# A change to a kernel

A Trainium2 kernel in raw Bass. Each change is traced through the code before it is run; then its result is given, and at the end why.

## The inputs

From the reference program:

~~~python
kernel_name = 'mk_sandwich_d1_jaxref_r8_8ca1ba'
_drawn_inputs = setup_inputs
def setup_inputs(seed: int=0):
    np.random.seed(seed)
    _w = jnp.asarray
    def _L0_attn_setup():
        import jax, jax.numpy as jnp
        import numpy as np
        key = jax.random.key(seed)
        k1, k2, k3, k4 = jax.random.split(key, 4)
        B, S, D_in, D_state, D_out = (8, 256, 128, 128, 128)
        x = jax.random.normal(k1, (B, S, D_in), dtype=jnp.float32)
        A = jax.random.uniform(k2, (D_state,), dtype=jnp.float32) * 0.1
        B_w = jax.random.uniform(k3, (D_state, D_in), dtype=jnp.float32, minval=-0.01, maxval=0.01)
        bound = 1.0 / np.sqrt(D_state)
        kw, kb = jax.random.split(k4)
        Wo = jax.random.uniform(kw, (D_out, D_state), dtype=jnp.float32, minval=-bound, maxval=bound)
        bo = jax.random.uniform(kb, (D_out,), dtype=jnp.float32, minval=-bound, maxval=bound)
        return {'x': x, 'A': A, 'B_w': B_w, 'Wo': Wo, 'bo': bo}
    _L0_attn_in = _L0_attn_setup()
    def _L0_ffn_setup():
        import jax, jax.numpy as jnp
        import numpy as np
        B, S, H = (2, 256, 128)
        E, I, K = (8, 512, 2)
        def _moe_forward(x, gate_w, wg, wu, wd):
            b, s, h = x.shape
            x_flat = x.reshape(-1, h)
            logits = x_flat @ gate_w.T
            top_v, top_i = jax.lax.top_k(logits, K)
            probs = jax.nn.softmax(top_v.astype(jnp.float32), axis=-1).astype(logits.dtype)
            one_hot = jax.nn.one_hot(top_i, E, dtype=probs.dtype)
            combine = jnp.einsum('tk,tke->et', probs, one_hot)
            def body(acc, ws):
                wge, wue, wde, we = ws
                hidden = jax.nn.silu(x_flat @ wge.T) * (x_flat @ wue.T)
                return (acc + we[:, None] * (hidden @ wde.T), None)
            out, _ = jax.lax.scan(body, jnp.zeros_like(x_flat), (wg, wu, wd, combine))
            return out.reshape(b, s, h)
        key = jax.random.key(seed)
        ks = jax.random.split(key, 5)
        scale_h = 1.0 / np.sqrt(H)
        scale_i = 1.0 / np.sqrt(I)
        x = jax.random.normal(ks[0], (B, S, H), dtype=jnp.float32)
        gate_w = jax.random.normal(ks[1], (E, H), dtype=jnp.float32) * scale_h
        wg = jax.random.normal(ks[2], (E, I, H), dtype=jnp.float32) * scale_h
        wu = jax.random.normal(ks[3], (E, I, H), dtype=jnp.float32) * scale_h
        wd = jax.random.normal(ks[4], (E, H, I), dtype=jnp.float32) * scale_i
        return {'x': x, 'gate_w': gate_w, 'wg': wg, 'wu': wu, 'wd': wd}
    _L0_ffn_in = _L0_ffn_setup()
    _d = {'L0_attn_x': _L0_attn_in['x'], 'L0_attn_A': _L0_attn_in['A'], 'L0_attn_B_w': _L0_attn_in['B_w'], 'L0_attn_Wo': _L0_attn_in['Wo'], 'L0_attn_bo': _L0_attn_in['bo'], 'L0_ffn_gate_w': _L0_ffn_in['gate_w'], 'L0_ffn_wg': _L0_ffn_in['wg'], 'L0_ffn_wu': _L0_ffn_in['wu'], 'L0_ffn_wd': _L0_ffn_in['wd']}
    _x0 = _d['L0_attn_x']
    _d['L0_attn_x'] = jax.random.normal(jax.random.fold_in(jax.random.key(seed), 1), (32, 256, 128), dtype=_x0.dtype)
    del _x0
    return _d
def setup_inputs(seed=0):
    import zlib
    import numpy as np
    out = dict(_drawn_inputs(seed))
    spreads = {}
    factors = {}
    for name, (base, spread) in spreads.items():
        noise = np.random.default_rng([zlib.crc32(name.encode()), seed]).standard_normal(out[name].shape)
        drawn = base * np.exp(spread * noise) if base else spread * noise
        out[name] = jnp.asarray(drawn.astype(out[name].dtype))
    for name, factor in factors.items():
        out[name] = (out[name] * factor).astype(out[name].dtype)
    return out
~~~

## The kernel

This version passes the check below. Parts that the changes do not touch are left out, as marked.

~~~python
from contextlib import ExitStack
import concourse.bass as bass
from concourse import mybir
F32 = mybir.dt.float32
F32R = mybir.dt.float32r
BF16 = mybir.dt.bfloat16
I32 = mybir.dt.int32
U32 = mybir.dt.uint32
ALU = mybir.AluOpType
ACT = mybir.ActivationFunctionType
AX = mybir.AxisListType
P = 128
EPS = 1e-5
def wait_for(eng, sem, value):
# ... lines 15 to 25 stand in the diff
        step(1, 1)
        lo = 2
    if lo < hi:
        with eng.Fori(lo // 2, hi // 2) as i:
            step(2 * i, 0)
            step(2 * i + 1, 1)
def build(nc, x, A, B_w, Wo, bo, gate_w, w_gate, w_up, w_down, out):
    NB, S, D = x.shape
    E, I, _ = w_gate.shape
    TPT = P // NB
    NT = S // TPT
    GT = 4
    NG = NT // GT
    NCH = 4
    GPC = NG // NCH
    IC = I // P
    NTOK = NT * P
# ... lines 43 to 48 stand in the diff
    x_sorted = nc.dram_tensor("x_sorted", [ROWS, D], F32, kind="Internal").ap()
    y_listed = nc.dram_tensor("y_listed", [MT * P, D], F32, kind="Internal").ap()
    ctx = ExitStack()
    with ctx:
        def sb(name, shape, dt=F32):
            return ctx.enter_context(nc.sbuf_tensor(name, shape, dt))
        def sem(name):
            return ctx.enter_context(nc.semaphore(name))
        ps = ctx.enter_context(nc.psum_tensor("ps", [P, 8, 512], F32))
        X = sb("X", [P, NT, D])
        H = sb("H", [P, NT, P])
# ... lines 60 to 64 left out
        ones_bf = sb("ones_bf", [P, P], BF16)
        ones_f = sb("ones_f", [P, P])
        below_f = sb("below_f", [E, E])
# ... lines 68 to 74 stand in the diff
        a_col = sb("a_col", [P, 1])
# ... lines 76 to 86 stand in the diff
        xeT_hi, xeT_lo = sb("xeT_hi", [P, 2, P], F32R), sb("xeT_lo", [P, 2, P], F32R)
        y_out = sb("y_out", [P, 2, D])
        xe = wstage[:, 0, :].rearrange("p (b d) -> p b d", b=XB)
        u_step = ps[:, 7, :]
        st = sb("st", [P, 2, GT, 6])
        mv = sb("mv", [P, 2, GT, 2])
        ve = sb("ve", [P, 2, GT])
        rs = sb("rs", [P, 2, GT])
# ... lines 95 to 108 left out
        pos = sb("pos", [P, 2, NT], I32)
        pos_w = sb("pos_w", [P, 2, 2, GT], I32)
        margin = sb("margin", [P, NT])
# ... lines 112 to 124 stand in the diff
        w_in = (w_in0, w_in1)
        pool_k, const_ok = sem("pool_k"), sem("const_ok")
        prep_t, prep_c = sem("prep_t"), sem("prep_c")
        w_t, w_hi_ok, w_lo_ok = sem("w_t"), sem("w_hi_ok"), sem("w_lo_ok")
        ln1_st, ln1_mv, ln1_ve, ln1_rs, ln1_x = (sem("ln1_" + n) for n in ("st", "mv", "ve", "rs", "x"))
        ln1_t, ln1_xT, bx_mm, bx_ok = sem("ln1_t"), sem("ln1_xT"), sem("bx_mm"), sem("bx_ok")
        u_ok, h_ok = sem("u_ok"), sem("h_ok")
        hs_ok, o_mm, o_st, o_mv, o_ve, o_rs, o_nm, o_n, x1_ok = (
            sem("o_" + n) for n in ("hs", "mm", "st", "mv", "ve", "rs", "nm", "n", "x1"))
        l2_st, l2_mv, l2_ve, l2_rs, l2_x, l2_t, l2_xT = (
            sem("l2_" + n) for n in ("st", "mv", "ve", "rs", "x", "t", "xT"))
# ... lines 136 to 158 stand in the diff
        def wg_parts(e):
            return [w[:, bass.ds(e * I, I)].rearrange("p (k i) -> p k i", k=IC) for w in (wg_hi, wg_lo)]
        def wu_parts(e):
            return [w[:, bass.ds(e * I, I)].rearrange("p (k i) -> p k i", k=IC) for w in (wu_hi, wu_lo)]
# ... lines 163 to 167 left out
        def _(sp):
            for c in range(NCH):
                for s in range(TPT):
                    sp.dma_start(X[s * NB:(s + 1) * NB, c * (NT // NCH):(c + 1) * (NT // NCH), :],
                                 x[:, c * (S // NCH) + s:(c + 1) * (S // NCH):TPT, :]).then_inc(x_in[c], 16)
                if c == 0:
                    sp.dma_start(small_w[:, 0, :], B_w).then_inc(small_in, 16)
                    sp.dma_start(small_w[:, 1, :], Wo).then_inc(small_in, 16)
# ... lines 176 to 181 stand in the diff
                    wait_for(sp, w_t, n - 1)
                    if which < 2:
                        src = w[bass.ds(e, 1), :, :].rearrange("a (k p) d -> p (a k) d", p=P)
                    else:
                        src = w[bass.ds(e, 1), :, :].rearrange("a d (k i) -> d (a k) i", i=P)
                    sp.dma_start(tiles4(wstage, u), src).then_inc(w_in[u], 16)
# ... lines 188 to 193 left out
            sp.wait_ge(w_t, NW)
            sp.wait_ge(tiles_ok, 1)
            sp.wait_ge(tailed, 16 * E)
            sp.wait_ge(fill_ok, 16 * E)
# ... lines 198 to 210 stand in the diff
                for b in range(XB):
                    load_rows(XB * i + b, b)
                    store_rows(XB * i + b - XB, b % 2)
            for b in range(XB):
                store_rows(MT - XB + b, b % 2)
            def store_out(g, u):
                sp.wait_ge(f_ok, g + 1)
                for s in range(TPT):
                    dst = out.rearrange("b (g t s) d -> g s b t d", t=GT, s=TPT)
                    sp.dma_start(dst[bass.ds(g, 1), s].rearrange("a b t d -> (a b) t d"),
                                 tiles4(tmp, u)[s * NB:(s + 1) * NB]).then_inc(out_ok[u], 16)
            in_pairs(sp, 0, NG, store_out)
            for u in range(2):
                sp.wait_ge(out_ok[u], 16 * TPT * NG // 2)
        @block.gpsimd
        def _(pool):
            pool.memset(ident[:], 0.0).then_inc(pool_k, 1)
            pool.memset(below[:], 0.0).then_inc(pool_k, 1)
            pool.memset(below_f[:], 0.0).then_inc(pool_k, 1)
            pool.memset(ones_bf[:], 1.0).then_inc(const_ok, 1)
# ... lines 231 to 236 stand in the diff
                               pattern=[[-1, P]], channel_multiplier=1).then_inc(const_ok, 1)
            pool.affine_select(out=below[:], in_=below[:], compare_op=ALU.is_ge, fill=1.0, base=0,
                               pattern=[[-1, P]], channel_multiplier=1).then_inc(const_ok, 1)
            pool.affine_select(out=below_f[:], in_=below_f[:], compare_op=ALU.is_ge, fill=1.0, base=0,
                               pattern=[[-1, E]], channel_multiplier=1).then_inc(const_ok, 1)
            iota = dict(allow_small_or_imprecise_dtypes=True)
            pool.iota(expert_id[:], [[0, GT], [1, E]], base=0, channel_multiplier=0, **iota).then_inc(const_ok, 1)
            pool.iota(expert_row[:], [[0, GT], [CAP, E]], base=0, channel_multiplier=0, **iota).then_inc(const_ok, 1)
            pool.iota(tile_no[:], [[1, MT]], base=0, channel_multiplier=0, **iota).then_inc(const_ok, 1)
# ... lines 246 to 252 stand in the diff
                def step(g, u):
                    pool.wait_ge(ready, g + 1)
                    pool.tensor_tensor(rs_[:, u, :], ve_[:, u, :], half[:], ALU.pow).then_inc(done, 1)
                return step
            in_pairs(pool, 0, NG, power(ve, rs, ln1_ve, ln1_rs))
            def route(g, u):
                pool.wait_ge(o_ve, g + 1)
                pool.tensor_tensor(rs[:, u, :], ve[:, u, :], half[:], ALU.pow).then_inc(o_rs, 1)
                pool.wait_ge(o_n, GT * g + GT)
                pool.tensor_tensor(X[:, bass.ds(GT * g, GT), :], X[:, bass.ds(GT * g, GT), :],
                                   tiles4(tmp, u), ALU.add).then_inc(x1_ok, 1)
# ... lines 264 to 266 left out
                pool.tensor_copy(pos[:, :, bass.ds(GT * g, GT)], pos_w[:, u, :, :]).then_inc(pos_kept, 1)
                for k in range(GT):
                    for c in range(2):
                        pool.indirect_dma_start(
                            out=x_sorted, out_offset=bass.IndirectOffsetOnAxis(
                                ap=pos_w[:, u, c, k:k + 1], axis=0),
                            in_=xh2[:, u, k * P:(k + 1) * P], in_offset=None,
                            bounds_check=ROWS - 1, oob_is_err=False).then_inc(scat[u], 16)
            in_pairs(pool, 0, NG, route)
            pool.wait_ge(tail_ok, 1)
            for e in range(E):
# ... lines 278 to 306 stand in the diff
            pe.transpose(ps[:, 0, 2 * P:2 * P + E], gate_in[:], ident[0:E, 0:E]).then_inc(prep_t, 1)
            pe.wait_ge(prep_c, 4)
            def bx_group(g, u):
# ... lines 310 to 316 left out
                pe.matmul(ps[:, 2 + u, :], BwT[:], tmp[:, u, :], start=True, stop=True).then_inc(bx_mm, 1)
# ... lines 318 to 329 left out
            def attend(g, u):
# ... lines 331 to 357 left out
                for k in range(GT - 1):
                    last = pe.matmul(rk[:, k + 1:GT, :], ones_bf[:],
                                     mem[:, u, k:k + 1, :].broadcast_to([P, GT - 1 - k, E]),
                                     start=False, stop=k == GT - 2)
                last.then_inc(rk_mm, 1)
            in_pairs(pe, 0, NG, attend)
            pe.wait_ge(ms_ok, NG)
# ... lines 365 to 376 stand in the diff
            def t_x(n, b, i):
                pe.wait_ge(xe_in[b], 16 * i + 16)
# ... lines 379 to 386 stand in the diff
                wait_for(pe, hid_ok, n - 1)
                for b, hi, lo in ((0, wg_hi, wg_lo), (2, wu_hi, wu_lo)):
                    acc = ps[:, b + u, :]
                    pe.matmul(acc, xeT_hi[:, u, :], hi[:, bass.ds(e * I, I)], start=True, stop=False)
                    pe.matmul(acc, xeT_hi[:, u, :], lo[:, bass.ds(e * I, I)], start=False, stop=False)
                    last = pe.matmul(acc, xeT_lo[:, u, :], hi[:, bass.ds(e * I, I)], start=False, stop=True)
                last.then_inc(gu_mm, 1)
# ... lines 394 to 400 left out
            def down(n, u, e):
                pe.wait_ge(hT_hi_ok, n + 1)
                pe.wait_ge(hT_lo_ok, n + 1)
                wait_for(pe, y_ok, n)
                for k in range(IC):
                    h, l = hT_hi[:, u, k * P:(k + 1) * P], hT_lo[:, u, k * P:(k + 1) * P]
                    pe.matmul(ps[:, 7, 0:2 * D], h, wd[:, bass.ds((e * IC + k) * 2 * D, 2 * D)],
                              start=k == 0, stop=False, skip_group_check=True)
# ... lines 409 to 438 stand in the diff
            act.activation(decay[:], a_col[:], ACT.Exp, scale=-1.0).then_inc(prep_c, 1)
            def bx_group(g, u):
                act.wait_ge(ln1_t, g + 1)
                wait_for(act, bx_mm, g - 1)
                act.copy(tmp[:, u, :], ps[:, u, :]).then_inc(ln1_xT, 1)
                act.wait_ge(bx_mm, g + 1)
                act.copy(H[:, bass.ds(GT * g, GT), :], tiles4(ps, 2 + u)).then_inc(bx_ok, 1)
            in_pairs(act, 0, NG, bx_group)
            for which, parts in enumerate((wg_parts, wu_parts, wd_parts)):
                def high(e, u, which=which, parts=parts):
                    act.wait_ge(w_t, which * E + e + 1)
                    act.copy(parts(e)[0], tiles4(ps, 4 + u)).then_inc(w_hi_ok, 1)
# ... lines 451 to 458 left out
            def attend(g, u):
# ... lines 460 to 464 left out
                for k in range(GT):
                    act.activation(tmp[:, u, k * P:(k + 1) * P], ps[:, 4 + u, k * P:(k + 1) * P], ACT.Identity,
                                   bias=nmr[:, u, k:k + 1], scale=rs[:, u, k:k + 1]).then_inc(o_n, 1)
# ... lines 468 to 494 left out
            with act.Fori(2, MT // 2) as i:
                for u in range(2):
                    n = 2 * i + u
                    xe_high(n, u)
                    hT_high(n - 2, u)
# ... lines 500 to 505 stand in the diff
            dve.tensor_scalar(a_col[:], a_col[:], 10.0, None, ALU.min).then_inc(prep_c, 1)
            dve.wait_ge(prep_t, 1)
            dve.tensor_copy(BwT[:], ps[:, 0, 0:P]).then_inc(prep_c, 1)
            dve.tensor_copy(WoT[:], ps[:, 0, P:2 * P]).then_inc(prep_c, 1)
            dve.tensor_copy(gateT[:], ps[:, 0, 2 * P:2 * P + E]).then_inc(prep_c, 1)
# ... lines 511 to 517 stand in the diff
                dve.tensor_scalar(ve_[:, u, :], mv_[:, u, :, 1], EPS, None, ALU.add).then_inc(s_ve, 1)
            def ln1(g, u):
                wait_for(dve, ln1_rs, g - 1)
                stats(lambda k: X[:, bass.ds(GT * g + k, 1), :], g, st, mv, ve, u, ln1_st, ln1_mv, ln1_ve)
                dve.wait_ge(ln1_rs, g + 1)
                wait_for(dve, ln1_t, g - 1)
                for k in range(GT):
                    dve.tensor_scalar(xT[:, u, k * P:(k + 1) * P], X[:, bass.ds(GT * g + k, 1), :],
                                      mv[:, u, k, 0:1], rs[:, u, k:k + 1],
                                      ALU.subtract, ALU.mult).then_inc(ln1_x, 1)
            for c in range(NCH):
                dve.wait_ge(x_in[c], 16 * TPT)
# ... lines 530 to 551 left out
            def attend(g, u):
# ... lines 553 to 555 left out
                dve.scalar_tensor_tensor(out=nmr[:, u, :], in0=mv[:, u, :, 0], scalar=-1.0, in1=rs[:, u, :],
                                         op0=ALU.mult, op1=ALU.mult).then_inc(o_nm, 1)
# ... lines 558 to 562 left out
                for k in range(GT):
                    dve.tensor_scalar(xh2[:, u, k * P:(k + 1) * P], X[:, bass.ds(GT * g + k, 1), :],
                                      mv2[:, u, k, 0:1], rs2[:, u, k:k + 1],
                                      ALU.subtract, ALU.mult).then_inc(l2_x, 1)
# ... lines 567 to 576 stand in the diff
                                  ALU.subtract).then_inc(mx_ok, 1)
                dve.wait_ge(mi_ok, GT * g + GT)
# ... lines 579 to 583 left out
                dve.tensor_tensor(mem[:, u, :, :], oh[:, u, 0, :, :], oh[:, u, 1, :, :], ALU.add).then_inc(mem_ok, 1)
                dve.wait_ge(mem_ok, g + 1)
                dve.tensor_reduce(gsum[:, u, :], mem[:, u, :, :].rearrange("p k e -> p e k"), AX.X,
                                  ALU.add).then_inc(gs_ok, 1)
# ... lines 588 to 590 left out
                dve.tensor_tensor(msum[:, u, :], gsum[:, u, :], msum[:, 1 - u, :], ALU.add).then_inc(ms_ok, 1)
                dve.wait_ge(rk_mm, g + 1)
                dve.tensor_tensor(rank[:, u, :, :], ps[:, 6 + u, 0:GT * E].rearrange("p (k e) -> p k e", k=GT),
                                  expert_row[:], ALU.add).then_inc(rk_ok, 1)
                dve.wait_ge(rk_ok, g + 1)
                for c in range(2):
                    dve.tensor_tensor(sel[:, u, c, :, :], oh[:, u, c, :, :], rank[:, u, :, :],
                                      ALU.mult).then_inc(sel_ok, 1)
                dve.wait_ge(sel_ok, 2 * g + 2)
# ... lines 600 to 666 stand in the diff
                dve.tensor_tensor(xeT_lo[:, u, :], ps[:, 6, 0:P], xeT_hi[:, u, :].bitcast(F32),
                                  ALU.subtract).then_inc(xe_lo, 1)
            def hidden(n, u):
                dve.wait_ge(silu_ok, n + 1)
                wait_for(dve, hT_t, n - 1)
                dve.tensor_tensor(hid[:, u, :], tmp[:, u, :], ps[:, 2 + u, :], ALU.mult).then_inc(hid_ok, 1)
            def hT_low(n, u):
                dve.wait_ge(hT_hi_ok, n + 1)
                wait_for(dve, y_mm, n - 1)
                dve.tensor_tensor(hT_lo[:, u, :], ps[:, 4 + u, :], hT_hi[:, u, :].bitcast(F32),
                                  ALU.subtract).then_inc(hT_lo_ok, 1)
# ... lines 678 to 700 left out
            hT_low(MT - 2, 0)
            y_copy(MT - 3, 1, MT // 2 - 2)
# ... lines 703 to 732 stand in the diff
            in_pairs(dve, 0, NG, finish)
_INS = ['L0_attn_x', 'L0_attn_A', 'L0_attn_B_w', 'L0_attn_Wo', 'L0_attn_bo', 'L0_ffn_gate_w',
# ... lines 735 to 752 left out
~~~

## The check

Each version is built for the chip and then run in the instruction-level simulator with its race detector on. The run must end, and the outputs must be finite and agree with the reference within bounds. A version can fail by a data race, a semaphore race, a deadlock, NaN or inf, wrong values, a read of memory that it has not written, or a refusal by the build. The simulator fills memory that was never written with NaN and refuses most reads of bytes that still belong to an earlier tile.

## Change 1, to the kernel above

~~~diff
--- before.py
+++ after.py
@@ -15,11 +15,14 @@
     if isinstance(value, int) and value <= 0:
         return
     eng.wait_ge(sem, value)
-def wait_apart(eng, settled, sem, value):
-    if not isinstance(value, int):
-        eng.lower_val(value)
+def wait_apart(eng, settled, *waits):
+    waits = [w for w in waits if not isinstance(w[1], int) or w[1] > 0]
+    for _, value in waits:
+        if not isinstance(value, int):
+            eng.lower_val(value)
     eng.wait_ge(settled, 1)
-    eng.wait_ge(sem, value)
+    for sem, value in waits:
+        eng.wait_ge(sem, value)
 def in_pairs(eng, lo, hi, step):
     if lo == 0:
         step(0, 0)
@@ -43,6 +46,7 @@
     CAP = NTOK + P
     MT = 2 * NTOK // P + E
     XB = 4
+    TPE = CAP // P
     SPARE = E * CAP
     ROWS = SPARE + E * P
     assert D == P and NB * TPT == P and NG % 2 == 0 and MT % XB == 0 and XB % 2 == 0 and I == GT * P
@@ -68,7 +72,8 @@
         half = sb("half", [P, GT])
         expert_id = sb("expert_id", [P, GT, E])
         expert_row = sb("expert_row", [P, GT, E])
-        tile_no = sb("tile_no", [E, MT])
+        tile_no = sb("tile_no", [P, MT])
+        eighths = sb("eighths", [1, MT // XB, XB])
         ecol = sb("ecol", [E, 2])
         tail_row = sb("tail_row", [P, E])
         decay = sb("decay", [P, 1])
@@ -76,11 +81,11 @@
         bo_row = sb("bo_row", [1, D])
         BwT, WoT = sb("BwT", [P, P]), sb("WoT", [P, P])
         gateT = sb("gateT", [P, E])
-        small_w = sb("small_w", [P, 2, P])
         gate_in = sb("gate_in", [E, P])
         wstage = sb("wstage", [P, 2, 512])
         xT = sb("xT", [P, 2, 512])
         tmp = sb("tmp", [P, 2, 512])
+        small_w = tmp[:, 1, 0:2 * P].rearrange("p (a i) -> p a i", a=2)
         xh2 = sb("xh2", [P, 2, 512])
         hid = sb("hid", [P, 2, 512])
         hT_hi, hT_lo = sb("hT_hi", [P, 2, 512], F32R), sb("hT_lo", [P, 2, 512], F32R)
@@ -112,13 +117,26 @@
         th = sb("th", [P, NT])
         prob = sb("prob", [P, 2, NT])
         tail = sb("tail", [P, E], I32)
-        cnt = sb("cnt", [E, 8])
-        cnt_i = sb("cnt_i", [E, 2], I32)
-        tb = sb("tb", [E, 4, MT])
-        tiles = sb("tiles", [1, 2, MT], I32)
+        tiles_of = sb("tiles_of", [P, E])
+        tiles_e = sb("tiles_e", [E, 1])
+        tiles_i = sb("tiles_i", [E, 1], I32)
+        level = sb("level", [E, TPE])
+        level_at = sb("level_at", [TPE, 1])
+        total = sb("total", [1, 3])
+        la, lb, lc, ld = (hid[0:n, h // 2, MT * (h % 2):MT * (h % 2) + MT] for h, n in enumerate((TPE, E, E, 1)))
+        rows = sb("rows", [1, MT], I32)
+        experts = sb("experts", [1, MT // XB], I32)
+        pk = sb("pk", [1, 2, MT // XB])
+        place_i = sb("place_i", [P, 2 * NT], I32)
+        place_t, place_e, place_n = (sb("place_" + n, [P, 2 * NT]) for n in ("t", "e", "n"))
+        pos_y = sb("pos_y", [P, 2, NT], I32)
+        last_i = sb("last_i", [P, NG], I32)
+        ratio = sb("ratio", [P, NT])
+        fst = sb("fst", [P, 2, GT, 6])
+        fmv = sb("fmv", [P, NT, 2])
+        fa, fb, fv = sb("fa", [P, NT]), sb("fb", [P, NT]), sb("fv", [P, NT])
+        halves = sb("halves", [P, NT])
         tail_i = sb("tail_i", [P, E], I32)
-        shift = sb("shift", [P, E])
-        pos_f, pos_y, pos_t = sb("pos_f", [P, 2 * NT]), sb("pos_y", [P, 2 * NT]), sb("pos_t", [P, 2 * NT])
         zero = sb("zero", [P, D])
         x_in = [sem(f"x_in{c}") for c in range(NCH)]
         small_in, w_in0, w_in1 = sem("small_in"), sem("w_in0"), sem("w_in1")
@@ -136,23 +154,26 @@
         lg_mm, lg_ok, mx_ok, mi_ok, oh_ok, mem_ok, gs_ok, ms_ok = (
             sem(n) for n in ("lg_mm", "lg_ok", "mx_ok", "mi_ok", "oh_ok", "mem_ok", "gs_ok", "ms_ok"))
         rk_mm, rk_ok, sel_ok, pos_ok = (sem(n) for n in ("rk_mm", "rk_ok", "sel_ok", "pos_ok"))
+        y_zero = sem("y_zero")
         pos_kept, pos_back = sem("pos_kept"), sem("pos_back")
         scat = [sem("scat0"), sem("scat1")]
-        yp, tl, ypos_ok = sem("yp"), sem("tl"), sem("ypos_ok")
+        tl, pl, wide = sem("tl"), sem("pl"), sem("wide")
         fill_ok = sem("fill_ok")
-        c_mm, c_ok, t_ok = sem("c_mm"), sem("c_ok"), sem("t_ok")
-        tiles_mm, tiles_ok, tail_ok, tailed = sem("tiles_mm"), sem("tiles_ok"), sem("tail_ok"), sem("tailed")
+        c_mm, l_ok = sem("c_mm"), sem("l_ok")
+        l_mm, tiles_ok, tail_ok, tailed = sem("l_mm"), sem("tiles_ok"), sem("tail_ok"), sem("tailed")
         xe_in = [sem(f"xe_in{b}") for b in range(XB)]
         xe_t, xe_hi, xe_lo = sem("xe_t"), sem("xe_hi"), sem("xe_lo")
         gu_mm, silu_ok, hid_ok, hT_t, hT_hi_ok, hT_lo_ok = (
             sem(n) for n in ("gu_mm", "silu_ok", "hid_ok", "hT_t", "hT_hi_ok", "hT_lo_ok"))
         y_mm, y_ok = sem("y_mm"), sem("y_ok")
         y_st = [sem("y_st0"), sem("y_st1")]
-        th_ok, pr_ok = sem("th_ok"), sem("pr_ok")
+        th_ok, pr_r, pr_ok = sem("th_ok"), sem("pr_r"), sem("pr_ok")
         gath = [sem("gath0"), sem("gath1")]
-        f_a, f_b, f_st, f_mv, f_ve, f_rs, f_n, f_ok = (
-            sem("f_" + n) for n in ("a", "b", "st", "mv", "ve", "rs", "n", "ok"))
+        f_kept = sem("f_kept")
+        mix_a, mixed = sem("mix_a"), sem("mixed")
+        f_st, f_mv, f_s, f_rs, f_n, f_ok = (sem("f_" + n) for n in ("st", "mv", "s", "rs", "n", "ok"))
         out_ok = [sem("out_ok0"), sem("out_ok1")]
+        CONSTANTS = 15 + XB
         NW = 3 * E
         def tiles4(buf, u):
             return buf[:, u, :].rearrange("p (k d) -> p k d", k=GT)
@@ -176,6 +197,11 @@
                     sp.dma_start(gate_in[:], gate_w).then_inc(small_in, 16)
                     sp.dma_start(bo_row[:], bo.rearrange("(a d) -> a d", a=1)).then_inc(small_in, 16)
                     sp.dma_start(a_col[:], A.rearrange("(d a) -> d a", a=1)).then_inc(small_in, 16)
+            sp.wait_ge(const_ok, CONSTANTS)
+            for k in range(MT // E):
+                sp.dma_start(y_listed[k * E * P:(k + 1) * E * P, :].rearrange("(a p) d -> p a d", p=P),
+                             zero[:].rearrange("p (a d) -> p a d", a=1).broadcast_to([P, E, D])
+                             ).then_inc(y_zero, 16)
             for which, w in enumerate((w_gate, w_up, w_down)):
                 def load(e, u, which=which, w=w):
                     n = which * E + e
@@ -198,13 +224,14 @@
             for u in range(2):
                 sp.wait_ge(scat[u], 16 * 2 * GT * NG // 2)
             def rows_of(n):
-                return sp.value_load(tiles[0:1, 0, bass.ds(n, 1)], min_val=0, max_val=ROWS - P)
+                return sp.value_load(rows[0:1, bass.ds(n, 1)], min_val=0, max_val=ROWS - P)
             def load_rows(n, b):
                 wait_for(sp, xe_t, n - XB + 1)
                 sp.dma_start(xe[:, b, :], x_sorted[bass.ds(rows_of(n), P), :]).then_inc(xe_in[b], 16)
             def store_rows(n, u):
                 sp.wait_ge(y_ok, n + 1)
                 sp.dma_start(y_listed[bass.ds(n * P, P), :], y_out[:, u, :]).then_inc(y_st[u], 16)
+            sp.wait_ge(y_zero, 16 * (MT // E))
             for b in range(XB):
                 load_rows(b, b)
             with sp.Fori(1, MT // XB) as i:
@@ -231,6 +258,7 @@
             pool.memset(ones_f[:], 1.0).then_inc(const_ok, 1)
             pool.memset(half[:], -0.5).then_inc(const_ok, 1)
             pool.memset(zero[:], 0.0).then_inc(const_ok, 1)
+            pool.memset(halves[:], -0.5).then_inc(const_ok, 1)
             pool.memset(msum[:], 0.0).then_inc(const_ok, 1)
             pool.wait_ge(pool_k, 3)
             pool.affine_select(out=ident[:], in_=ident[:], compare_op=ALU.not_equal, fill=1.0, base=0,
@@ -246,7 +274,9 @@
             pool.iota(ecol[:, 0:1], [[0, 1]], base=0, channel_multiplier=1, **iota).then_inc(const_ok, 1)
             pool.iota(ecol[:, 1:2], [[0, 1]], base=0, channel_multiplier=CAP, **iota).then_inc(const_ok, 1)
             pool.iota(tail_row[:], [[CAP, E]], base=0, channel_multiplier=1, **iota).then_inc(const_ok, 1)
-            pool.wait_ge(const_ok, 14)
+            for b in range(XB):
+                pool.memset(eighths[:, :, b], 8.0 ** b).then_inc(const_ok, 1)
+            pool.wait_ge(const_ok, CONSTANTS)
             for k in range(E):
                 pool.dma_start(x_sorted[SPARE + k * P:SPARE + (k + 1) * P, :], zero[:]).then_inc(fill_ok, 16)
             def power(ve_, rs_, ready, done):
@@ -278,29 +308,83 @@
                 pool.indirect_dma_start(
                     out=x_sorted, out_offset=bass.IndirectOffsetOnAxis(ap=tail[:, e:e + 1], axis=0),
                     in_=zero[:], in_offset=None, bounds_check=ROWS - 1, oob_is_err=False).then_inc(tailed, 16)
+            steps = [0]
+            def chained(ins):
+                steps[0] += 1
+                ins.then_inc(pl, 1)
+                pool.wait_ge(pl, steps[0])
+            va, vb = xT[:, 0, 0:2 * NT], xT[:, 0, 2 * NT:4 * NT]
+            flat = pos[:].rearrange("p c t -> p (c t)")
+            pool.wait_ge(pos_kept, NG)
             for u in range(2):
-                pool.wait_ge(y_st[u], 16 * MT // 2)
                 pool.wait_ge(scat[u], 16 * 2 * GT * NG // 2)
-            pool.wait_ge(ypos_ok, 1)
+            pool.wait_ge(wide, 1)
+            chained(pool.tensor_scalar(place_i[:], flat, 1.0 / P, (P - 1) / (2.0 * P), ALU.mult, ALU.subtract))
+            chained(pool.tensor_copy(place_t[:], place_i[:]))
+            chained(pool.memset(place_e[:], 0.0))
+            for e in range(1, E):
+                chained(pool.tensor_scalar(va, place_t[:], float(e * TPE), None, ALU.is_ge))
+                chained(pool.tensor_tensor(place_e[:], place_e[:], va, ALU.add))
+            chained(pool.tensor_scalar(va, place_e[:], float(TPE), None, ALU.mult))
+            chained(pool.tensor_tensor(vb, place_t[:], va, ALU.subtract))
+            chained(pool.memset(place_n[:], 0.0))
+            for e in range(E):
+                chained(pool.tensor_scalar(va, place_e[:], float(e), None, ALU.is_gt))
+                chained(pool.tensor_tensor(va, va, vb, ALU.add))
+                chained(pool.tensor_scalar(va, va, tiles_of[:, e:e + 1], None, ALU.min))
+                chained(pool.tensor_tensor(place_n[:], place_n[:], va, ALU.add))
+            chained(pool.partition_all_reduce(place_e[:], place_n[:], P, bass.bass_isa.ReduceOp.max))
+            width = 2 * NT
+            while width > NG:
+                if width == 2 * NT:
+                    one, two = place_e[:, 0:NT], place_e[:, NT:2 * NT]
+                else:
+                    one, two = (place_e[:, 0:width].rearrange("p (n h) -> p n h", h=2)[:, :, h] for h in range(2))
+                width //= 2
+                chained(pool.tensor_tensor(va[:, 0:width], two, one, ALU.subtract))
+                chained(pool.tensor_scalar(va[:, 0:width], va[:, 0:width], 0.0, None, ALU.max))
+                chained(pool.tensor_tensor(vb[:, 0:width], va[:, 0:width], one, ALU.add))
+                chained(pool.tensor_copy(place_e[:, 0:width], vb[:, 0:width]))
+            chained(pool.tensor_scalar(last_i[:], place_e[:, 0:NG], 0.5, 0.25, ALU.mult, ALU.subtract))
+            chained(pool.tensor_tensor(place_n[:], place_n[:], place_t[:], ALU.subtract))
+            chained(pool.tensor_scalar(place_n[:], place_n[:], float(P), None, ALU.mult))
+            chained(pool.tensor_copy(place_i[:], place_n[:]))
+            chained(pool.tensor_tensor(pos_y[:].rearrange("p c t -> p (c t)"), place_i[:], flat, ALU.add))
+            pool.wait_ge(pr_ok, 3)
             def gather(g, u):
-                wait_for(pool, f_b, GT * (g - 1))
-                if not isinstance(g, int):
-                    pool.wait_ge(gath[u], 8 * 2 * GT * (g - u))
-                pool.tensor_copy(pos_w[:, u, :, :], pos[:, :, bass.ds(GT * g, GT)]).then_inc(pos_back, 1)
-                wait_apart(pool, const_ok, pos_back, g + 1)
-                for k in range(GT):
-                    for c, buf in enumerate((xh2, hid)):
+                half_last = pool.value_load(last_i[0:1, bass.ds(g, 1)], min_val=0, max_val=MT // 2 - 1)
+                wait_apart(pool, const_ok, (y_st[0], half_last * 16 + 16), (y_st[1], half_last * 16 + 16),
+                           (gath[u], 0 if isinstance(g, int) else 8 * 2 * GT * (g - u)), (mixed, g - 1))
+                pool.tensor_copy(pos_w[:, u, :, :], pos_y[:, :, bass.ds(GT * g, GT)]).then_inc(pos_back, 1)
+                wait_apart(pool, const_ok, (pos_back, g + 1))
+                for k in range(GT):
+                    for c, buf in enumerate((xh2, xT)):
                         pool.indirect_dma_start(
                             out=buf[:, u, k * P:(k + 1) * P], out_offset=None, in_=y_listed,
-                            in_offset=bass.IndirectOffsetOnAxis(
-                                ap=pos_w[:, u, c, k:k + 1], axis=0),
+                            in_offset=bass.IndirectOffsetOnAxis(ap=pos_w[:, u, c, k:k + 1], axis=0),
                             bounds_check=MT * P - 1, oob_is_err=False).then_inc(gath[u], 16)
-                pool.wait_ge(f_ve, g + 1)
-                pool.tensor_tensor(rs[:, u, :], ve[:, u, :], half[:], ALU.pow).then_inc(f_rs, 1)
-            in_pairs(pool, 0, NG, gather)
+            def mix(g, u):
+                pool.wait_ge(gath[u], 16 * 2 * GT if isinstance(g, int) else 8 * 2 * GT * (g - u) + 16 * 2 * GT)
+                pool.tensor_tensor(tiles4(xT, u), tiles4(xT, u),
+                                   ratio[:, bass.ds(GT * g, GT)].rearrange("p (k a) -> p k a", a=1)
+                                   .broadcast_to([P, GT, D]), ALU.mult).then_inc(mix_a, 1)
+                pool.wait_ge(mix_a, g + 1)
+                pool.tensor_tensor(H[:, bass.ds(GT * g, GT), :], tiles4(xT, u), tiles4(xh2, u),
+                                   ALU.add).then_inc(mixed, 1)
+            gather(0, 0)
+            gather(1, 1)
+            mix(0, 0)
+            with pool.Fori(1, NG // 2) as i:
+                gather(2 * i, 0)
+                mix(2 * i - 1, 1)
+                gather(2 * i + 1, 1)
+                mix(2 * i, 0)
+            mix(NG - 1, 1)
+            pool.wait_ge(f_s, 3)
+            pool.tensor_tensor(fv[:], fv[:], halves[:], ALU.pow).then_inc(f_rs, 1)
         @block.tensor
         def _(pe):
-            pe.wait_ge(const_ok, 14)
+            pe.wait_ge(const_ok, CONSTANTS)
             pe.wait_ge(small_in, 16 * 5)
             pe.transpose(ps[:, 0, 0:P], small_w[:, 0, :], ident[:])
             pe.transpose(ps[:, 0, P:2 * P], small_w[:, 1, :], ident[:])
@@ -365,12 +449,16 @@
             pe.wait_ge(rk_ok, NG)
             pe.matmul(ps[0:E, 0, 0:1], msum[:, 1, :], ones_bf[:, 0:1], start=True, stop=True)
             pe.matmul(ps[:, 0, E:2 * E], ones_bf[:], msum[:, 1, :], start=True, stop=True).then_inc(c_mm, 1)
-            pe.wait_ge(c_ok, 1)
-            pe.matmul(ps[0:E, 1, 0:1], below_f[:], cnt[:, 1:2], start=True, stop=True)
-            pe.matmul(ps[0:E, 1, 1:2], ones_f[0:E, 0:E], cnt[:, 1:2], start=True, stop=True).then_inc(c_mm, 1)
-            pe.wait_ge(t_ok, 1)
-            pe.matmul(ps[0:1, 2, 0:MT], ones_f[0:E, 0:1], tb[:, 2, :], start=True, stop=True)
-            pe.matmul(ps[0:1, 3, 0:MT], ones_f[0:E, 0:1], tb[:, 3, :], start=True, stop=True).then_inc(tiles_mm, 1)
+            pe.wait_ge(l_ok, 2)
+            pe.matmul(ps[0:TPE, 1, 0:1], level[:], ones_f[0:E, 0:1], start=True, stop=True)
+            pe.matmul(ps[0:1, 1, 2:3], ones_f[0:E, 0:1], tiles_e[:], start=True, stop=True).then_inc(l_mm, 1)
+            pe.wait_ge(l_ok, 3)
+            pe.matmul(ps[0:E, 2, 0:MT], ones_f[0:TPE, 0:E], la[:], start=True, stop=True).then_inc(l_mm, 1)
+            pe.wait_ge(l_ok, 5)
+            pe.matmul(ps[0:E, 3, 0:MT], ones_f[0:E, 0:E], lb[:], start=True, stop=False)
+            pe.matmul(ps[0:E, 3, 0:MT], below_f[:], lc[:], start=False, stop=True).then_inc(l_mm, 1)
+            pe.wait_ge(l_ok, 6)
+            pe.matmul(ps[0:1, 1, 4:4 + MT], ones_f[0:E, 0:1], la[0:E, :], start=True, stop=True).then_inc(l_mm, 1)
             pe.wait_ge(tiles_ok, 1)
             pe.wait_ge(w_lo_ok, NW)
             pe.wait_ge(w_hi_ok, NW)
@@ -379,8 +467,10 @@
                 wait_for(pe, xe_hi, n)
                 wait_for(pe, xe_lo, n)
                 pe.transpose(ps[:, 6, 0:P], xe[:, b, :], ident[:]).then_inc(xe_t, 1)
-            def expert_of(n):
-                return pe.value_load(tiles[0:1, 1, bass.ds(n, 1)], min_val=0, max_val=E - 1)
+            def experts_of(i):
+                packed = pe.value_load(experts[0:1, bass.ds(i, 1)], min_val=0, max_val=E ** (2 * XB - 1) - 1)
+                return [(packed // E ** j) % E for j in range(2 * XB - 1)]
+            assert E == 8
             def gate_up(n, u, e):
                 pe.wait_ge(xe_hi, n + 1)
                 pe.wait_ge(xe_lo, n + 1)
@@ -409,30 +499,32 @@
                     last = pe.matmul(ps[:, 7, 0:D], l, wd[:, bass.ds((e * IC + k) * 2 * D, D)],
                                      start=False, stop=k == IC - 1, skip_group_check=True)
                 last.then_inc(y_mm, 1)
+            first = experts_of(0)
             t_x(0, 0, 0)
-            gate_up(0, 0, expert_of(0))
+            gate_up(0, 0, first[3])
             t_x(1, 1, 0)
-            gate_up(1, 1, expert_of(1))
+            gate_up(1, 1, first[4])
             t_x(2, 2, 0)
             t_h(0, 0)
-            gate_up(2, 0, expert_of(2))
+            gate_up(2, 0, first[5])
             t_x(3, 3, 0)
             t_h(1, 1)
-            down(0, 0, expert_of(0))
-            gate_up(3, 1, expert_of(3))
+            down(0, 0, first[3])
+            gate_up(3, 1, first[6])
             with pe.Fori(1, MT // XB) as i:
+                listed = experts_of(i)
                 for b in range(XB):
                     n = XB * i + b
-                    now, before = expert_of(n), expert_of(n - 3)
                     t_x(n, b, i)
                     t_h(n - 2, b % 2)
-                    down(n - 3, 1 - b % 2, before)
-                    gate_up(n, b % 2, now)
+                    down(n - 3, 1 - b % 2, listed[b])
+                    gate_up(n, b % 2, listed[b + 3])
+            final = experts_of(MT // XB - 1)
             t_h(MT - 2, 0)
-            down(MT - 3, 1, expert_of(MT - 3))
+            down(MT - 3, 1, final[4])
             t_h(MT - 1, 1)
-            down(MT - 2, 0, expert_of(MT - 2))
-            down(MT - 1, 1, expert_of(MT - 1))
+            down(MT - 2, 0, final[5])
+            down(MT - 1, 1, final[6])
         @block.scalar
         def _(act):
             act.wait_ge(prep_c, 4)
@@ -500,6 +592,15 @@
                     silu(n, u)
             hT_high(MT - 2, 0)
             hT_high(MT - 1, 1)
+            act.wait_ge(f_s, 5)
+            def finish(g, u):
+                if not isinstance(g, int):
+                    act.wait_ge(out_ok[u], 8 * TPT * (g - u))
+                for k in range(GT):
+                    act.activation(tmp[:, u, k * P:(k + 1) * P], H[:, bass.ds(GT * g + k, 1), :], ACT.Identity,
+                                   bias=fb[:, bass.ds(GT * g + k, 1)],
+                                   scale=fa[:, bass.ds(GT * g + k, 1)]).then_inc(f_n, 1)
+            in_pairs(act, 0, NG, finish)
         @block.vector
         def _(dve):
             dve.wait_ge(small_in, 16 * 5)
@@ -511,7 +612,7 @@
             def stats(src, g, st_, mv_, ve_, u, s_st, s_mv, s_ve):
                 for k in range(GT):
                     dve.bn_stats(st_[:, u, k, :], src(k)).then_inc(s_st, 1)
-                wait_apart(dve, const_ok, s_st, GT * g + GT)
+                wait_apart(dve, const_ok, (s_st, GT * g + GT))
                 for k in range(GT):
                     dve.bn_aggr(mv_[:, u, k, :], st_[:, u, k, :]).then_inc(s_mv, 1)
                 dve.wait_ge(s_mv, GT * g + GT)
@@ -567,10 +668,10 @@
                 dve.wait_ge(lg_mm, g + 1)
                 dve.tensor_copy(lg[:, u, :, :], ps[:, 2 + u, 0:GT * E].rearrange("p (k e) -> p k e", k=GT)
                                 ).then_inc(lg_ok, 1)
-                wait_apart(dve, const_ok, lg_ok, g + 1)
+                wait_apart(dve, const_ok, (lg_ok, g + 1))
                 for k in range(GT):
                     dve.max(out=mx[:, u, k, :], in_=lg[:, u, k, :]).then_inc(mx_ok, 1)
-                wait_apart(dve, const_ok, mx_ok, (GT + 1) * g + GT)
+                wait_apart(dve, const_ok, (mx_ok, (GT + 1) * g + GT))
                 for k in range(GT):
                     dve.max_index(mi[:, u, k, :], mx[:, u, k, :], lg[:, u, k, :]).then_inc(mi_ok, 1)
                 dve.tensor_tensor(margin[:, bass.ds(GT * g, GT)], mx[:, u, :, 0], mx[:, u, :, 1],
@@ -600,67 +701,58 @@
                 wait_for(dve, pos_kept, g - 1)
                 with nc.allow_low_precision(reason="whole numbers below 2^24"):
                     dve.tensor_reduce(pos_w[:, u, :, :], sel[:, u, :, :, :], AX.X, ALU.add).then_inc(pos_ok, 1)
-            dve.wait_ge(const_ok, 14)
+            dve.wait_ge(const_ok, CONSTANTS)
             in_pairs(dve, 0, NG, attend)
+            steps = [0]
+            def chained(ins):
+                steps[0] += 1
+                ins.then_inc(tl, 1)
+                dve.wait_ge(tl, steps[0])
             dve.wait_ge(c_mm, 1)
-            cs = sem("cs")
-            dve.tensor_scalar(cnt_i[:, 0:1], ps[0:E, 0, 0:1], float(P - 1), None, ALU.add).then_inc(cs, 1)
             dve.tensor_tensor(tail[:], ps[:, 0, E:2 * E], tail_row[:], ALU.add).then_inc(tail_ok, 1)
-            dve.tensor_scalar(tail_i[:], ps[:, 0, E:2 * E], float(P - 1), None, ALU.add).then_inc(tl, 1)
-            dve.wait_ge(tl, 1)
-            dve.tensor_single_scalar(tail_i[:], tail_i[:], 7, ALU.arith_shift_right).then_inc(tl, 1)
-            dve.wait_ge(tl, 2)
-            dve.tensor_scalar(shift[:], tail_i[:], float(P), -float(CAP), ALU.mult, ALU.add).then_inc(tl, 1)
-            dve.wait_ge(cs, 1)
-            dve.tensor_single_scalar(cnt_i[:, 1:2], cnt_i[:, 0:1], 7, ALU.arith_shift_right).then_inc(cs, 1)
-            dve.wait_ge(cs, 2)
-            dve.tensor_copy(cnt[:, 1:2], cnt_i[:, 1:2]).then_inc(c_ok, 1)
-            dve.wait_ge(c_ok, 1)
-            dve.wait_ge(c_mm, 2)
-            dve.tensor_copy(cnt[:, 2:3], ps[0:E, 1, 0:1]).then_inc(cs, 1)
-            dve.tensor_tensor(cnt[:, 3:4], ps[0:E, 1, 0:1], cnt[:, 1:2], ALU.add).then_inc(cs, 1)
-            dve.tensor_copy(cnt[:, 6:7], ps[0:E, 1, 1:2]).then_inc(cs, 1)
-            dve.wait_ge(cs, 5)
-            dve.scalar_tensor_tensor(out=cnt[:, 4:5], in0=cnt[:, 2:3], scalar=-float(P), in1=ecol[:, 1:2],
-                                     op0=ALU.mult, op1=ALU.add).then_inc(cs, 1)
-            dve.tensor_scalar(cnt[:, 5:6], cnt[:, 6:7], -float(P), float(SPARE), ALU.mult, ALU.add
-                              ).then_inc(cs, 1)
-            dve.tensor_scalar(tb[:, 0, :], tile_no[:], cnt[:, 2:3], None, ALU.is_ge).then_inc(cs, 1)
-            dve.wait_ge(cs, 8)
-            dve.scalar_tensor_tensor(out=tb[:, 1, :], in0=tile_no[:], scalar=cnt[:, 3:4], in1=tb[:, 0, :],
-                                     op0=ALU.is_lt, op1=ALU.mult).then_inc(cs, 1)
-            dve.tensor_scalar(tb[:, 2, :], tile_no[:], float(P), cnt[:, 4:5], ALU.mult, ALU.add).then_inc(cs, 1)
-            dve.wait_ge(cs, 10)
-            dve.tensor_tensor(tb[:, 2, :], tb[:, 2, :], tb[:, 1, :], ALU.mult).then_inc(cs, 1)
-            dve.tensor_scalar(tb[:, 3, :], tb[:, 1, :], ecol[:, 0:1], None, ALU.mult).then_inc(cs, 1)
-            dve.tensor_scalar(tb[0:1, 0, :], tile_no[0:1, :], cnt[0:1, 6:7], None, ALU.is_ge).then_inc(cs, 1)
-            dve.wait_ge(cs, 13)
-            dve.tensor_scalar(tb[0:1, 1, :], tile_no[0:1, :], float(P), cnt[0:1, 5:6], ALU.mult,
-                              ALU.add).then_inc(cs, 1)
-            dve.wait_ge(cs, 14)
-            dve.tensor_tensor(tb[0:1, 1, :], tb[0:1, 1, :], tb[0:1, 0, :], ALU.mult).then_inc(cs, 1)
-            dve.wait_ge(cs, 15)
-            dve.tensor_tensor(tb[0:1, 2, :], tb[0:1, 2, :], tb[0:1, 1, :], ALU.add).then_inc(t_ok, 1)
-            dve.wait_ge(tiles_mm, 1)
-            dve.tensor_copy(tiles[:, 0, :], ps[0:1, 2, 0:MT]).then_inc(cs, 1)
-            dve.wait_ge(cs, 16)
-            dve.tensor_copy(tiles[:, 1, :], ps[0:1, 3, 0:MT]).then_inc(tiles_ok, 1)
+            chained(dve.tensor_scalar(tiles_i[:], ps[0:E, 0, 0:1], float(P - 1), None, ALU.add))
+            chained(dve.tensor_single_scalar(tiles_i[:], tiles_i[:], 7, ALU.arith_shift_right))
+            dve.tensor_copy(tiles_e[:], tiles_i[:]).then_inc(l_ok, 1)
+            dve.wait_ge(l_ok, 1)
+            dve.tensor_scalar(level[:], tile_no[0:E, 0:TPE], tiles_e[:, 0:1], None, ALU.min).then_inc(l_ok, 1)
+            chained(dve.tensor_scalar(tail_i[:], ps[:, 0, E:2 * E], float(P - 1), None, ALU.add))
+            chained(dve.tensor_single_scalar(tail_i[:], tail_i[:], 7, ALU.arith_shift_right))
+            dve.tensor_copy(tiles_of[:], tail_i[:]).then_inc(wide, 1)
+            dve.wait_ge(l_mm, 1)
+            chained(dve.tensor_copy(total[:, 0:1], ps[0:1, 1, 2:3]))
+            chained(dve.tensor_copy(level_at[:], ps[0:TPE, 1, 0:1]))
+            dve.tensor_scalar(la[:], tile_no[0:TPE, :], level_at[:, 0:1], None, ALU.is_ge).then_inc(l_ok, 1)
+            dve.wait_ge(l_mm, 2)
+            dve.tensor_scalar(lb[:], ps[0:E, 2, 0:MT], -1.0, tiles_e[:, 0:1], ALU.add, ALU.min).then_inc(l_ok, 1)
+            dve.tensor_scalar(lc[:], ps[0:E, 2, 0:MT], -1.0, tiles_e[:, 0:1], ALU.add, ALU.is_lt).then_inc(l_ok, 1)
+            chained(dve.tensor_scalar(ld[:], ps[0:1, 2, 0:MT], float(P), -float(P), ALU.mult, ALU.add))
+            dve.wait_ge(l_mm, 3)
+            dve.tensor_tensor(la[0:E, :], ps[0:E, 3, 0:MT], tile_no[0:E, :], ALU.is_le).then_inc(l_ok, 1)
+            chained(dve.tensor_scalar(total[:, 1:2], total[:, 0:1], -float(P), float(SPARE), ALU.mult, ALU.add))
+            chained(dve.tensor_scalar(lb[0:1, :], tile_no[0:1, :], float(P), total[:, 1:2], ALU.mult, ALU.add))
+            chained(dve.tensor_scalar(lc[0:1, :], tile_no[0:1, :], total[:, 0:1], None, ALU.is_lt))
+            chained(dve.tensor_tensor(ld[:], ld[:], lb[0:1, :], ALU.subtract))
+            dve.wait_ge(l_mm, 4)
+            chained(dve.tensor_scalar(la[0:1, :], ps[0:1, 1, 4:4 + MT], -1.0, None, ALU.add))
+            chained(dve.scalar_tensor_tensor(out=ld[:], in0=la[0:1, :], scalar=float(CAP), in1=ld[:],
+                                             op0=ALU.mult, op1=ALU.add))
+            chained(dve.tensor_tensor(ld[:], ld[:], lc[0:1, :], ALU.mult))
+            chained(dve.tensor_tensor(rows[:], ld[:], lb[0:1, :], ALU.add))
+            four = la[0:1, :].rearrange("p (i b) -> p i b", b=XB)
+            chained(dve.tensor_tensor(ld[:].rearrange("p (i b) -> p i b", b=XB), four, eighths[:], ALU.mult))
+            chained(dve.tensor_reduce(pk[:, 0, :], ld[:].rearrange("p (i b) -> p i b", b=XB), AX.X, ALU.add))
+            chained(dve.tensor_tensor(pk[:, 1, :], pk[:, 0, :], four[:, :, 0], ALU.subtract))
+            chained(dve.tensor_scalar(pk[:, 1, :], pk[:, 1, :], 1.0 / E, None, ALU.mult))
+            chained(dve.tensor_scalar(pk[:, 0, :], pk[:, 0, :], float(E ** 3), None, ALU.mult))
+            chained(dve.tensor_copy(experts[:, 0:1], pk[:, 0, 0:1]))
+            dve.tensor_tensor(experts[:, 1:], pk[:, 0, 1:], pk[:, 1, 0:MT // XB - 1], ALU.add).then_inc(tiles_ok, 1)
             dve.wait_ge(th_ok, 1)
             dve.tensor_scalar(prob[:, 0, :], th[:], 0.5, 0.5, ALU.mult, ALU.add).then_inc(pr_ok, 1)
             dve.tensor_scalar(prob[:, 1, :], th[:], -0.5, 0.5, ALU.mult, ALU.add).then_inc(pr_ok, 1)
-            dve.wait_ge(pos_kept, NG)
-            dve.tensor_copy(pos_f[:], pos[:].rearrange("p c t -> p (c t)")).then_inc(yp, 1)
-            dve.wait_ge(yp, 1)
-            dve.wait_ge(tl, 3)
-            dve.tensor_copy(pos_y[:], pos_f[:]).then_inc(yp, 1)
-            for e in range(1, E):
-                dve.wait_ge(yp, 2 * e)
-                dve.tensor_scalar(pos_t[:], pos_f[:], float(e * CAP), shift[:, e - 1:e], ALU.is_ge,
-                                  ALU.mult).then_inc(yp, 1)
-                dve.wait_ge(yp, 2 * e + 1)
-                dve.tensor_tensor(pos_y[:], pos_y[:], pos_t[:], ALU.add).then_inc(yp, 1)
-            dve.wait_ge(yp, 2 * E)
-            dve.tensor_copy(pos[:].rearrange("p c t -> p (c t)"), pos_y[:]).then_inc(ypos_ok, 1)
+            dve.wait_ge(pr_ok, 2)
+            dve.reciprocal(ratio[:], prob[:, 0, :]).then_inc(pr_r, 1)
+            dve.wait_ge(pr_r, 1)
+            dve.tensor_tensor(ratio[:], ratio[:], prob[:, 1, :], ALU.mult).then_inc(pr_ok, 1)
             def xe_low(n, u):
                 dve.wait_ge(xe_hi, n + 1)
                 wait_for(dve, gu_mm, n - 1)
@@ -703,30 +795,29 @@
             hT_low(MT - 1, 1)
             y_copy(MT - 2, 0, MT // 2 - 1)
             y_copy(MT - 1, 1, MT // 2 - 1)
-            dve.wait_ge(pr_ok, 2)
+            def final_stats(g, u):
+                dve.wait_ge(mixed, g + 1)
+                wait_for(dve, f_kept, g - 1)
+                for k in range(GT):
+                    dve.bn_stats(fst[:, u, k, :], H[:, bass.ds(GT * g + k, 1), :]).then_inc(f_st, 1)
+                wait_apart(dve, const_ok, (f_st, GT * g + GT))
+                for k in range(GT):
+                    dve.bn_aggr(mv[:, u, k, :], fst[:, u, k, :]).then_inc(f_mv, 1)
+                dve.wait_ge(f_mv, GT * g + GT)
+                dve.tensor_copy(fmv[:, bass.ds(GT * g, GT), :], mv[:, u, :, :]).then_inc(f_kept, 1)
+            in_pairs(dve, 0, NG, final_stats)
+            dve.wait_ge(f_kept, NG)
+            dve.tensor_tensor(fa[:], prob[:, 0, :], prob[:, 0, :], ALU.mult).then_inc(f_s, 1)
+            dve.wait_ge(f_s, 1)
+            dve.tensor_tensor(fv[:], fa[:], fmv[:, :, 1], ALU.mult).then_inc(f_s, 1)
+            dve.wait_ge(f_s, 2)
+            dve.tensor_scalar(fv[:], fv[:], EPS, None, ALU.add).then_inc(f_s, 1)
+            dve.wait_ge(f_rs, 1)
+            dve.tensor_tensor(fa[:], prob[:, 0, :], fv[:], ALU.mult).then_inc(f_s, 1)
+            dve.wait_ge(f_s, 4)
+            dve.scalar_tensor_tensor(out=fb[:], in0=fmv[:, :, 0], scalar=-1.0, in1=fa[:],
+                                     op0=ALU.mult, op1=ALU.mult).then_inc(f_s, 1)
             def finish(g, u):
-                if isinstance(g, int):
-                    dve.wait_ge(gath[u], 16 * 2 * GT)
-                else:
-                    dve.wait_ge(gath[u], 8 * 2 * GT * (g - u) + 16 * 2 * GT)
-                    dve.wait_ge(out_ok[u], 8 * TPT * (g - u))
-                for k in range(GT):
-                    c = slice(k * P, (k + 1) * P)
-                    dve.tensor_scalar(tmp[:, u, c], xh2[:, u, c], prob[:, 0, bass.ds(GT * g + k, 1)], None,
-                                      ALU.mult).then_inc(f_a, 1)
-                dve.wait_ge(f_a, GT * g + GT)
-                for k in range(GT):
-                    c = slice(k * P, (k + 1) * P)
-                    dve.scalar_tensor_tensor(out=tmp[:, u, c], in0=hid[:, u, c],
-                                             scalar=prob[:, 1, bass.ds(GT * g + k, 1)], in1=tmp[:, u, c],
-                                             op0=ALU.mult, op1=ALU.add).then_inc(f_b, 1)
-                dve.wait_ge(f_b, GT * g + GT)
-                stats(lambda k: tmp[:, u, k * P:(k + 1) * P], g, st, mv, ve, u, f_st, f_mv, f_ve)
-                dve.wait_ge(f_rs, g + 1)
-                for k in range(GT):
-                    c = slice(k * P, (k + 1) * P)
-                    dve.tensor_scalar(tmp[:, u, c], tmp[:, u, c], mv[:, u, k, 0:1], rs[:, u, k:k + 1],
-                                      ALU.subtract, ALU.mult).then_inc(f_n, 1)
                 dve.wait_ge(f_n, GT * g + GT)
                 dve.tensor_tensor(tiles4(tmp, u), tiles4(tmp, u), X[:, bass.ds(GT * g, GT), :],
                                   ALU.add).then_inc(f_ok, 1)
~~~

### Trace

1. Inventory of the diff, in order.
   - `wait_apart` takes several (sem, value) pairs and drops non-positive integers.
   - `TPE = CAP // P` is added. `tile_no` becomes [P, MT], and `eighths` is new.
   - `small_w` becomes a view of `tmp[:, 1, 0:256]`.
   - The tile tables are rebuilt. `la`..`ld` are views of `hid`, and `pos_y`, `last_i`, `ratio`, `fst`, `fmv`, `fa`, `fb`, `fv` and `halves` are new.
   - Semaphores are added: `y_zero`, `pl`, `wide`, `l_ok`, `l_mm`, `pr_r`, `f_kept`, `mix_a`, `mixed`, `f_s`. `CONSTANTS = 15 + XB`.
   - SP zeroes `y_listed`, and the row table becomes `rows`.
   - Pool computes tile places, gathers by group behind partial `y_st` waits, and mixes into `H`.
   - PE uses a new matmul chain in banks 1 to 3 and packed expert numbers.
   - ACT gets a `finish` that writes `tmp`.
   - DVE builds the new tables, then runs `final_stats`, the scale arithmetic and a shorter `finish`.

2. Sizes: NB=32, TPT=4, NT=64, NG=16, MT=136, XB=4, CAP=8320, TPE=65, SPARE=66560, ROWS=67584.

3. Constants. The old count was 14. `halves` adds one and the `eighths` loop adds four, which gives 19 = 15 + 4. All waits for the full count use `CONSTANTS`, and Pool waits on nothing from SP before then, so SP's new wait is met.

4. `small_w` over `tmp`. Does ACT overwrite it too early? ACT starts behind `act.wait_ge(prep_c, 4)`. That needs the DVE copies, which wait on `prep_t`, raised by the last PE transpose. The Trainium skill states that matmuls complete in program order, so both `small_w` reads are over.

5. Level tables.
   - `level` summed over experts gives the number of tiles before each level. The `la` column sum is level+1. Bank 3 then holds the tiles before the level plus the lower experts present, because `below_f[p, i]` is 1 for p < i. Counting places ≤ n gives expert+1.
   - An absent expert shares the start of the next present one, so the last match is the right expert. For n ≥ total the count is 8, which gives expert 7.
   - Rows for those tiles are SPARE + 128(n − total). Total is at least 128, so the largest is SPARE + 896 = ROWS − P, inside the `value_load` bound.

6. Ordering of that chain.
   - `l_ok` is 1 for `tiles_e`, 2 `level`, 3 `la`, 4 and 5 `lb` and `lc`, 6 the second `la`. PE waits 2, 3, 5, 6.
   - PE writes bank 1 again only behind `l_ok` 6, after the chained DVE reads of `total` and `level_at`.
   - DVE rewrites `la[0:E]` after `l_mm` 3, when the matmul that read the first `la` has finished.
   - Bank 0 stays with DVE until `tiles_ok`. No bank is shared at once.

7. Packed experts. `pk[:, 0]` is d0+8d1+64d2+512d3, times 512, plus the previous entry's d1..d3. At i=1, b=0, `down(1, …, listed[0])` takes the previous d1; at b=3, `down(4, …, listed[3])` takes the current d0. At the end, `final[4]` is tile 133 = 4·33+1. The largest value is 8^7−1, exact in fp32. The digits come from `//` and `%` on a loaded value; no printed line shows the builder refusing these.

8. Pool places. `place_n` sums min(tiles, level + (e' < e)), matching the order in step 5. Going from t + r/128 − 127/256 to an integer needs rounding to nearest; the Trainium skill does not say which rounding applies. `last_i` = 0.5x − 0.25 depends on the same. The halvings 128→64→32→16 combine both choices and then four adjacent tiles, which is one group.

9. Partial store waits. Can `(y_st[u], half_last * 16 + 16)` be met by different stores? The body of `y_copy` is left out, though its third argument (68−2 for tile 133) looks like a store count guarding `y_out` reuse. The gather names all of `y_listed` while later rows are being stored. Its indices touch only rows already waited for, and `y_zero` ensures the rest was written. No conflict follows from the printed rows.

10. Gather's buffer reuse, g=2i+u. One group makes eight DMAs of 16, so `gath[u]` grows by 128. `gather` waits 8·8·2i = 128i, all earlier rounds, and `mixed` ≥ g−1, so the mix of g−2 has finished with `xh2` and `xT`. At g=14, `gath[0]` ≥ 896 and `mixed` ≥ 13, as needed.

11. Does `mix` wait for its own gather? The line is `pool.wait_ge(gath[u], 16 * 2 * GT if isinstance(g, int) else 8 * 2 * GT * (g - u) + 16 * 2 * GT)`.
    - `mix(0, 0)`: integer, waits 128, correct for the first use of `gath[0]`.
    - i=1: `mix(1, 1)` with a loop value: 64·0+128 = 128. `mix(2, 0)`: 64·2+128 = 256. Both correct.
    - i=7: `mix(13, 1)`: 64·12+128 = 896, the seventh group on `gath[1]`. `mix(14, 0)`: 64·14+128 = 1024.
    - After the loop: `mix(NG - 1, 1)`. `NG` is a Python integer, so g=15 takes the integer branch and waits `gath[1]` ≥ 128. Group 15 is the eighth on that semaphore and needs 1024.

12. Does another line order gather 15 before `mix(15, 1)`? At i=7 `gather(15, 1)` issues eight DMAs into `xh2[:, 1]` and `xT[:, 1]`. Then `mix(14, 0)` waits on `gath[0]`, not on `gath[1]`, and then comes `mix(15, 1)`. Its wait of 128 has been satisfied since group 1, because `gather(15, 1)` itself required `gath[1]` ≥ 896. The other wait, `mix_a` ≥ 16, follows the first read and concerns Pool's own multiply. Pool queue order does not help: the Trainium skill says that only the full completion count on the semaphore shows that a DMA's data has landed. So the multiply reads and writes `xT[:, 1]`, and the add reads `xh2[:, 1]`, with the DMA writes unordered against them.

13. Remaining places. `final_stats` guards `fst` and `mv` by `f_kept`. `f_s` runs 1..5, with Pool at 3 and ACT at 5. ACT's `finish` waits `out_ok[u]` ≥ 64i, and its integer cases are only g = 0 and 1, so that same branch is right there. The scaling p0·(y0 + r·y1), with variance p0²·v + EPS, is correct. ACT's dynamic `bias` and `scale` slices are new; no rule named in the Trainium skill forbids them.

14. Weighing. The missing wait in step 11 is present on every schedule, since no semaphore value joins gather 15 to `mix(15, 1)`. Stale values for the last group could be the consequence on a chip, but the race detector meets the unordered accesses first. The rounding and the dynamic operands stay unproved. The forecast is a data race on `xT[:, 1]` and `xh2[:, 1]`.

Verdict before the run: it fails with a data race (chance of passing: 4 in 100).

### Result

The version failed with a data race.

~~~text
RaceCondition: Single-core race (core 0)
READ(xT) without proper synchronization with prior op WRITE(xT) that updates gath1 to 928, but this READ only waited on gath1 >= 896. The prior op is SDMA packets on SWDGE queue 0 (qPoolDynamic) engines 0,1,2,3,4,5,6,7,8,9,10,11,12,13,14,15 (#265 on engine 0).
Prior Instruction I-1055 :  PL DMACopy out=[dt.float32@xT_set+512:[[1024, 128], [1, 128]]] in=[dt.float32@y_listed_set:[[128, 17408], [1, 128]], dt.int32@pos_w_set+12:[[16, 128], [1, 1]], R[Pool_val_17407_1053]] queue=qPoolDynamic mode=Copy oob_is_err=False cce_op=AluOpType.bypass single_packet=False ant_dge_precooked=False  update:S[gath1]+=16
Current Instruction I-1091 :  PL TensorTensor wait:S[gath1]>=128 out=[dt.float32@xT_set+512:[[1024, 128], [1, 512]]] in=[dt.float32@xT_set+512:[[1024, 128], [1, 512]], dt.float32@ratio_set+60:[[64, 128], [1, 4], [0, 128]]] op=AluOpType.mult  update:S[mix_a]++1
~~~

## Trying a fix

Step 11 found this: the instruction's own `gath1` wait is 128, and 896 is the gather's. The unlanded write is group 15's second DMA, reaching 928 into `xT[:, 1]`. The repair must make `mix(NG - 1, 1)` wait for 1024; the loop formula also gives `mix(0, 0)` its 128.

~~~diff
--- before.py
+++ after.py
@@ -365,5 +365,5 @@
                             bounds_check=MT * P - 1, oob_is_err=False).then_inc(gath[u], 16)
             def mix(g, u):
-                pool.wait_ge(gath[u], 16 * 2 * GT if isinstance(g, int) else 8 * 2 * GT * (g - u) + 16 * 2 * GT)
+                pool.wait_ge(gath[u], 8 * 2 * GT * (g - u) + 16 * 2 * GT)
                 pool.tensor_tensor(tiles4(xT, u), tiles4(xT, u),
                                    ratio[:, bass.ds(GT * g, GT)].rearrange("p (k a) -> p k a", a=1)
~~~

The final mix now waits for all eight group-15 transfers: 64·14 + 128 = 1024, exactly the total that eight groups add to `gath[1]`, so the wait can be met. The other integer branches printed here serve only groups 0 and 1 and stay right. No semaphore or space is added. What remains is the tail that the race hid: `final_stats`, the scale arithmetic, both `finish` bodies and the final values, including the rounding assumed for the places. Chance of passing: 86 in 100.

The patched version passed the check.

The pass confirms that the corrected count can be met and that the check finds no second fault behind the race; the patched version was not run on a chip. The patch cures the fault: `mix(NG - 1, 1)` now waits for its own eight transfers, while `mix(0, 0)` and the loop values are unchanged. It gives up no legitimate overlap and no part of the change. The printed code shows no other place to mend.

## Why change 1 failed

The deciding rule is from the Trainium skill: only a DMA's full semaphore count shows that its data has landed.

Before the change, `finish` on DVE carried the same kind of integer branch, but `in_pairs` calls it with integers only for groups 0 and 1, each the first on its semaphore. The hand-written epilogue took that away.

On a chip nothing orders these gathers before the multiply and add either, so stale rows could enter the last group (not run).

The trace in hindsight. The deciding steps are 11, whose counts hold, and 12, which rightly finds no other ordering line. One detail of step 1 is wrong and nothing rests on it: `pos_y` is not new, since the diff redeclares the earlier float [P, 2 * NT] tensor as an I32 [P, 2, NT] one.

The message names only the `xT` pair; the `xh2[:, 1]` half of the finding rests on the same missing wait, likely but not reported. Step 9 leaned on `y_copy`, whose body is left out. The patched version's pass, with only this line changed, settles for the simulator and these inputs the doubts on rounding in step 8, partial store waits in step 9 and dynamic `bias` and `scale` slices in step 13. It settles nothing about the chip.

To carry over. When a loop is software-pipelined by hand, evaluate every cumulative DMA wait at the epilogue call too: an `isinstance(g, int)` branch written for the first trip also catches a last trip whose index is a Python integer.
